# A change to a kernel

A Trainium2 kernel in raw Bass for eight cores. Each change is traced through the code before it is run; then its result is given, and at the end why.

## The inputs

The reference program's inputs, by name, type and shape, before any split over the cores:

~~~text
L0_attn_hidden_states: float32 [8, 512, 128]
L0_attn_Wq: float32 [128, 128]
L0_attn_Wk: float32 [128, 128]
L0_attn_Wv: float32 [128, 128]
L0_attn_Wb: float32 [128, 4]
L0_attn_conv_w_q: float32 [128, 4]
L0_attn_conv_w_k: float32 [128, 4]
L0_attn_conv_w_v: float32 [128, 4]
L0_attn_fir_short_w: float32 [4, 32, 5]
L0_attn_fir_long_w: float32 [4, 32, 64]
L0_attn_mlp_w1: float32 [144, 128]
L0_attn_mlp_b1: float32 [128]
L0_attn_mlp_w2: float32 [128, 4]
L0_attn_mlp_b2: float32 [4]
L0_attn_logit_temp: float32 [1]
L0_attn_conv_res_logit: float32 [4]
L0_attn_rms_w: float32 [32]
L0_attn_Wo: float32 [128, 128]
L0_ffn_W_r: float32 [128, 128]
L0_ffn_W_k: float32 [128, 128]
L0_ffn_W_v: float32 [128, 128]
L0_ffn_mu_r: float32 [128]
L0_ffn_mu_k: float32 [128]
L1_attn_in_proj_w: float32 [512, 128]
L1_attn_conv1d_w: float32 [256, 1, 4]
L1_attn_conv1d_bias: float32 [256]
L1_attn_x_proj_w: float32 [96, 256]
L1_attn_dt_proj_w: float32 [256, 64]
L1_attn_dt_proj_b: float32 [256]
L1_attn_A_log: float32 [256, 16]
L1_attn_D: float32 [256]
L1_attn_conv1db_w: float32 [256, 1, 4]
L1_attn_conv1db_bias: float32 [256]
L1_attn_x_projb_w: float32 [96, 256]
L1_attn_dt_projb_w: float32 [256, 64]
L1_attn_dt_projb_b: float32 [256]
L1_attn_A_b_log: float32 [256, 16]
L1_attn_D_b: float32 [256]
L1_attn_out_proj_w: float32 [128, 256]
L1_attn_fft_conv_w: float32 [512, 512, 5]
L1_attn_fft_conv_b: float32 [512]
L1_ffn_integration_weight: float32 [128]
L1_ffn_mu: float32 [128]
L1_ffn_router_w1: float32 [128, 32]
L1_ffn_router_b1: float32 [32]
L1_ffn_router_w2: float32 [32, 8]
L1_ffn_router_b2: float32 [8]
L1_ffn_halt_w1: float32 [128, 32]
L1_ffn_halt_b1: float32 [32]
L1_ffn_halt_w2: float32 [32, 1]
L1_ffn_halt_b2: float32 [1]
L1_ffn_expert_w1: float32 [8, 256, 64]
L1_ffn_expert_b1: float32 [8, 64]
L1_ffn_expert_w2: float32 [8, 64, 384]
L1_ffn_expert_b2: float32 [8, 384]
L1_ffn_shared_w1: float32 [256, 64]
L1_ffn_shared_b1: float32 [64]
L1_ffn_shared_w2: float32 [64, 384]
L1_ffn_shared_b2: float32 [384]
L1_ffn_shared_weight: float32 []
L1_ffn_refine_w1: float32 [128, 256]
L1_ffn_refine_b1: float32 [256]
L1_ffn_refine_w2: float32 [256, 128]
L1_ffn_refine_b2: float32 [128]
~~~

## The kernel

This version passes the check below. Parts that the changes do not touch are left out, as marked.

~~~python
import concourse.bass as bass
from concourse import mybir
from contextlib import ExitStack
import numpy as np
F32 = mybir.dt.float32
BF16 = mybir.dt.bfloat16
ALU = mybir.AluOpType
ACT = mybir.ActivationFunctionType
AXX = mybir.AxisListType.X
B, L, D = 8, 512, 128
H, DK, CH = 4, 32, 32
NCH = L // CH
FIR_S, FIR_L = 5, 64
NS = 16
NT = L // 128
TAPS = 5
NF = L // 2 + 3
NC = NF + 4
# ... lines 19 to 56 left out
    time = np.stack([np.cos(a), np.sin(a)])[:, :, :NF].reshape(2, NT, 128, NF).transpose(2, 0, 1, 3)
# ... lines 58 to 80 left out
WCOLS = _n
TAT, _n = {}, 0
for _name, _v in shape_tables().items():
    TAT[_name] = (_n, _v.shape[1])
    _n += _v.shape[1]
# ... lines 86 to 91 stand in the diff
class Sems(dict):
    def __init__(self, nc, stack, stage):
        self.nc, self.stack, self.stage = nc, stack, stage
    def __missing__(self, name):
        self[name] = self.stack.enter_context(self.nc.semaphore(f"{self.stage}_{name}"))
# ... lines 97 to 109 left out
    def link(ins):
        n[0] += 1
        ins.then_inc(sem, 1)
        eng.wait_ge(sem, n[0])
    return link
class Mem:
    def __init__(self, nc, ctx):
        sb = lambda n, s, d=F32: ctx.enter_context(nc.sbuf_tensor(n, s, d))
# ... lines 118 to 124 stand in the diff
        self.small = sb("small", [128, 128])
        self.inp_basis = sb("inp_basis", [128, 256])
        self.ones = sb("ones_mean", [128, 128])[:, :]
        self.x = sb("x", [128, L])
        self.hp = sb("h_padded", [128, PAD + L])
        self.work = sb("work", [128, 83, L])
        self.xd, self.hd = self.work[:, 80, :], self.work[:, 81, :]
        self.qkvw = self.work[:, 73:76, :].rearrange("p q (j n) -> p q j n", j=4)
        self.rows = nc.dram_tensor("scan_rows", (4, 128, 2 * L), F32)
# ... lines 134 to 142 left out
        self.ps = [ctx.enter_context(nc.psum_tensor(f"ps{i}", [128, 512], F32)) for i in range(8)]
    def W(self, name):
        a, n = WAT[name]
        return self.w[:, a:a + n]
    def T(self, name):
        a, n = TAT[name]
        return self.t[:, a:a + n]
    def s(self, i):
        return self.work[:, i, :]
# ... lines 152 to 156 left out
        self.m, self.h_no, self.L, self.NT = m, h, L // 2, NT // 2
        self.cols = slice(self.L * h, self.L * h + self.L)
        self.ones, self.small, self.sel, self.W, self.T = m.ones, m.small, m.sel, m.W, m.T
        self.xd, self.hd = m.xd[:, self.cols], m.hd[:, self.cols]
        self.ps = [m.ps[4 * h + i % 4][:, 0:self.L] for i in range(8)]
    def s(self, i):
        return self.m.work[:, i, self.cols]
SM = {"temp": 0, "res": 1, "pconst": 5, "sw": 21, "omsw": 22, "A": 23, "one_mu_r": 87, "one_mu_k": 88}
COMPUTE = ("tensor", "vector", "scalar", "gpsimd")
def emit(eng, parts):
    due = [(next(p, None), i, p) for i, p in enumerate(parts)]
    due = [x for x in due if x[0] is not None]
    while due:
        _, i, p = due.pop(due.index(min(due, key=lambda x: x[:2])))
# ... lines 171 to 178 left out
        for i, (start, (_, progs)) in enumerate(self.stages):
# ... lines 180 to 195 left out
def stage_sems(nc, stack, stream, count):
    if "gpsimd" not in stream.engines or len(stream.stages) == 1:
        return [Sems(nc, stack, name) for _, (name, _) in stream.stages]
    pools = [[stack.enter_context(nc.semaphore(f"pool{side}_{i}")) for i in range(count)] for side in range(2)]
# ... lines 200 to 213 left out
def ln_tensor(nc, pe, S, m, x, scr, banks, loaded=0):
# ... lines 215 to 223 left out
def ln_vector(nc, v, S, m, x, h, scr, banks):
    yield 1
    v.wait_ge(S["ln_mean"], 1)
    nc.vector.tensor_tensor(m.s(scr[0]), x, m.ps[banks[0]][:, :], ALU.subtract).then_inc(S["ln_centred"], 1)
# ... lines 228 to 245 left out
def load_all(sp, m, d):
    two = lambda slot: m.work[:, slot:slot + 2, :].rearrange("p a n -> p (a n)")
    n = m.loads
    sp.dma_start(m.x[:, :], d["x"].rearrange("o c t -> (o c) t")).then_inc(n["x"], 16)
    sp.dma_start(prep_of(m)[:, 0:640], d["prep"]).then_inc(n["prep"], 16)
    sp.dma_start(m.work[:, TAPS_AT:TAPS_AT + 3, :], d["taps"].rearrange("p (a n) -> p a n", a=3)).then_inc(n["taps"], 16)
    sp.dma_start(m.t[:, :], d["tab"]).then_inc(n["tables"], 16)
    at = WAT["fir_l"][0]
    for j in range(SHIFTS):
        src = d["w"][:, at + SHIFTS - 1 - j:at + FIR_L - j].rearrange("(q c) k -> c q k", q=4)
        sp.dma_start(raw_taps(m)[32 * j:32 * j + 32, :, 0:FIR_L - SHIFTS + 1], src).then_inc(n["tap_weights"], 16)
    sp.dma_start(m.w[:, 0:W_FIRST], d["w"][:, 0:W_FIRST]).then_inc(n["w_first"], 16)
    sp.dma_start(two(BASIS_AT)[:, 0:768], d["basis"]).then_inc(n["basis"], 16)
    sp.dma_start(m.fw, d["fw"].rearrange("p (t k n) -> p t k n", t=TAPS, k=4)).then_inc(n["taps_fft"], 16)
    sp.dma_start(m.w[:, W_FIRST:], d["w"][:, W_FIRST:]).then_inc(n["w_rest"], 16)
    sp.dma_start(m.dft, d["time"].rearrange("p (a t n) -> p a t n", a=2, t=NT)).then_inc(n["dft"], 16)
    sp.dma_start(m.inv[:, :, :], d["inv"].rearrange("p (a n) -> p a n", a=4)).then_inc(n["inverse_dft"], 16)
def constants(nc, m):
    prep, sm = prep_of(m), m.small
    AT = 45
    def vector(v, S):
        yield AT
        link = linker(v, S["chain"])
# ... lines 269 to 291 left out
        pc = sm[:, 5:21].rearrange("p (h k) -> p h k", k=4)[:, :, 0]
# ... lines 293 to 308 left out
    def tensor(pe, S):
# ... lines 310 to 318 left out
        rates = sm[:, 23:87].rearrange("p (a g r) -> p a g r", a=4, r=4)
        for b in range(4):
            for r in range(4):
                last = nc.tensor.matmul(m.ps[5][32 * r:32 * r + 32, 16 * b:16 * b + 16], m.T("ident")[:, 32 * b:32 * b + 32], rates[:, :, :, r], start=True, stop=True)
        last.then_inc(S["decay_rows"], 1)
# ... lines 324 to 330 stand in the diff
QN, KN, KB, VS, VB, BETA = 3, 4, 5, 6, 8, 9
RQ, RK, KBT, VT, KT = 10, 13, 11, 12, 13
NAT, ATT_ST = 15, 19
XST, ZST, XTST, ST_ALL, WST = 0, 1, 2, 4, 10
# ... lines 335 to 351 left out
def l0_inputs(nc, m, d):
    vs = m.work[:, VS:VS + 2, :].rearrange("p a n -> p (a n)")[:, 64:64 + L]
    def sync(sp, S):
        yield 0
        load_all(sp, m, d)
        sp.wait_ge(m.marks["values"], 1)
        padded = m.work[:, VS:VS + 2, :].rearrange("p a n -> p (a n)")
        for q in range(4):
            for j in range(SHIFTS):
                first = 64 - REACH - j
                sp.dma_start(shifted_values(m)[32 * j:32 * j + 32, q, :], padded[32 * q:32 * q + 32, first:first + REACH + L]).then_inc(m.loads["shifted"], 16)
    def tap_weights(g, S):
# ... lines 364 to 367 left out
        for q in range(4):
            nc.gpsimd.tensor_tensor(stacked_taps(m)[:, q, :, :], m.T("ident_st").unsqueeze(1).to_broadcast([128, FIR_GROUPS, 32]),
                                    weights[:, q, :].unsqueeze(2).to_broadcast([128, FIR_GROUPS, 32]), ALU.mult).then_inc(m.marks["tap_weights"], 1)
    def tensor(pe, S):
# ... lines 372 to 385 left out
        for i, slot in enumerate((0, 1)):
            pe.wait_ge(S["squares"], i + 1)
            nc.tensor.matmul(m.ps[1 + i][:, :], m.T("head_ones"), m.s(slot), start=True, stop=True).then_inc(S["norms"], 1)
# ... lines 389 to 411 left out
    def vector(v, S):
        yield 0
        link = linker(v, S["chain"])
# ... lines 415 to 421 left out
        for t in ln_vector(nc, v, S, m, m.x[:, :], m.h, (0, 1, 2), (0, 1)):
            yield t
            if t == 7:
                v.wait_ge(m.loads["prep"], 16)
                v.wait_ge(m.loads["taps"], 16)
                for p in range(3):
                    nc.vector.tensor_tensor(m.qkvw[:, p, :, :], prep_of(m)[:, 128 * p:128 * p + 128].unsqueeze(1).to_broadcast([128, 4, 128]),
                                            m.work[:, TAPS_AT + p, :].rearrange("p (j n) -> p j n", j=4), ALU.mult).then_inc(S["qkvw"], 1)
# ... lines 430 to 450 left out
def l0_delta(nc, m):
# ... lines 452 to 474 left out
    def tensor(pe, S):
# ... lines 476 to 532 left out
        for g in range(2):
            pe.wait_ge(S["rest"], g + 1)
# ... lines 535 to 557 left out
    def vector(v, S):
        yield 0
        link = linker(v, S["link"])
# ... lines 561 to 578 left out
            link(nc.vector.tensor_tensor(ch(m.s(XST)[:, gc]), ch(m.s(ZST)[:, gc]), gmask("ident_st"), ALU.add))
            nc.vector.transpose(m.s(XTST)[:, gc], m.s(XST)[:, gc]).then_inc(S["xt"], 1)
        for i, s in enumerate(LEVELS):
            yield T_LEVEL[i]
            for g in range(2):
# ... lines 584 to 586 left out
                nc.vector.tensor_tensor(ch(m.s(ZST)[:, gc]), ch(m.s(WST)[:, gc]), gmask("ident_st"), ALU.add).then_inc(S["z_plus"], 1)
# ... lines 588 to 596 left out
        for g in range(2):
            v.wait_ge(S["axr"], g + 1)
            nc.vector.scalar_tensor_tensor(R[:, :, gcol(g)], halves(AXR_PS[g]), high, R[:, :, gcol(g)], ALU.mult, ALU.add).then_inc(S["rest"], 1)
        yield T_WU
        yield T_KWU
        for g in range(2):
# ... lines 603 to 605 left out
            nc.vector.scalar_tensor_tensor(ch(m.s(XTST)[:, gc]), ch(m.s(XST)[:, gc]), -1.0, gmask("ident_st"), ALU.mult, ALU.add).then_inc(S["pt"], 1)
        for g in range(2):
# ... lines 608 to 611 left out
            nc.vector.tensor_tensor(m.s(ZST)[:, gc], m.s(QN)[:, gc], m.s(XST)[:, gc], ALU.subtract).then_inc(S["g_st"], 1)
# ... lines 613 to 623 left out
    def scalar(a, S):
        yield 0
        for g in range(2):
            a.wait_ge(S["nat"], g + 1)
            nc.scalar.activation(m.s(ATT_ST)[:, gcol(g)], halves(GRAM_PS[g])[:, 0, :], ACT.Copy).then_inc(S["att_sb"], 1)
        yield T_AXR
        for g in range(2):
            a.wait_ge(S["xr"], g + 1)
            nc.scalar.activation(XR[:, :, gcol(g)], halves(XR_PS[g]), ACT.Copy, scale=low).then_inc(S["xr_sb"], 1)
        yield T_WU
        for g in range(2):
            a.wait_ge(S["wu"], g + 1)
            nc.scalar.activation(WU[:, :, gcol(g)], halves(WU_PS[g]), ACT.Copy).then_inc(S["wu_sb"], 1)
        yield T_KWU
        for g in range(2):
            a.wait_ge(S["pt"], g + 1)
            n0, n1 = GRP * g, min(GRP * g + GRP, NCH - 1)
            nc.scalar.activation(m.s(ST_ALL)[:, 32 * n0 + 32:32 * n1 + 32], halves(KWU_PS[g])[:, 1, 0:32 * (n1 - n0)], ACT.Copy).then_inc(S["ku_sb"], 1)
        for g in range(2):
            a.wait_ge(S["g_st"], g + 1)
            nc.scalar.activation(m.s(AU)[:, gcol(g)], halves(AWU_PS[g])[:, 1, :], ACT.Copy).then_inc(S["au_sb"], 1)
        a.wait_ge(S["fir_pe"], 1)
        nc.scalar.activation(m.s(FL), m.ps[FIR_PS][:, :], ACT.Copy)
    def gpsimd(g_, S):
        yield 0
        g_.wait_ge(S["att_sb"], 2)
        nc.gpsimd.tensor_tensor(ch(m.s(ATT_ST)), ch(m.s(ATT_ST)), st_over_chunks(m.T("causal_st")), ALU.mult).then_inc(S["attn"], 1)
    return "delta", {"tensor": tensor, "vector": vector, "scalar": scalar, "gpsimd": gpsimd}
def l0_gate(nc, m):
# ... lines 653 to 662 left out
    def tensor(pe, S):
# ... lines 664 to 675 left out
        for h in range(4):
            yield 16 + 2.2 * h
            if h == 0:
                pe.wait_ge(S["stats"], 4)
            bank = m.ps[3 + h]
            nc.tensor.matmul(bank[:, :], m.W("W1s")[:, 128 * h:128 * h + 128], m.s(ST), start=False, stop=True).then_inc(S["hid"], 1)
# ... lines 682 to 691 left out
            last = nc.tensor.transpose(m.ps[1][0:16, 128 * t:128 * t + 128], pr[:, 16 * t:16 * t + 16], m.T("ident"))
# ... lines 693 to 695 left out
        for k in range(4):
            nc.tensor.matmul(m.ps[PB[k]][:, :], m.T("prob_sel")[0:16, 128 * k:128 * k + 128], m.s(PRT)[0:16, :], start=True, stop=True).then_inc(S["prob_bc"], 1)
        yield 42
        pe.wait_ge(S["o_sq"], 1)
        nc.tensor.matmul(m.ps[1][:, :], m.T("head_mean"), m.s(T1), start=True, stop=True).then_inc(S["o_ms"], 1)
# ... lines 701 to 703 left out
    def scalar(a, S):
# ... lines 705 to 711 left out
        nc.scalar.activation(m.s(ST)[0:16, :], m.ps[0][0:16, :], ACT.Copy).then_inc(S["stats"], 1)
        nc.scalar.activation(m.s(ST)[64:80, :], m.ps[1][0:16, :], ACT.Copy).then_inc(S["stats"], 1)
        nc.scalar.activation(m.s(ST)[96:112, :], m.ps[2][0:16, :], ACT.Sqrt, scale=32.0).then_inc(S["stats"], 1)
# ... lines 715 to 724 left out
        nc.scalar.activation(m.s(PRT)[0:16, :], m.ps[1][0:16, :], ACT.Copy).then_inc(S["probs_sb"], 1)
# ... lines 726 to 733 left out
    def vector(v, S):
        yield 0
        link = linker(v, S["chain"])
# ... lines 737 to 740 left out
        v.wait_ge(S["stats"], 3)
        nc.vector.tensor_tensor(m.s(ST)[32:48, :], m.ps[2][0:16, :], m.s(M2)[0:16, :], ALU.subtract).then_inc(S["stats"], 1)
# ... lines 743 to 747 left out
        nc.vector.tensor_tensor(j4(lg), j4(lg), b16(mx), ALU.subtract).then_inc(S["shifted"], 1)
# ... lines 749 to 753 left out
        pc = m.small[:, 5:21].unsqueeze(1).to_broadcast([128, 4, 16])
        t16 = lambda ap: ap.rearrange("p (t k) -> p t k", t=4)
        nc.vector.scalar_tensor_tensor(t16(pr), t16(pr), 1.0 - 2.0 * 0.08, pc, ALU.mult, ALU.add).then_inc(S["probs"], 1)
# ... lines 757 to 759 left out
        for k in range(1, 4):
# ... lines 761 to 763 left out
            add = nc.vector.tensor_tensor(m.s(O), m.s(O), m.s(T2), ALU.add)
# ... lines 765 to 775 left out
def l0_ffn(nc, m):
    R, K, K2 = 3, 4, 5
    def tensor(pe, S):
# ... lines 779 to 781 left out
        for i in range(2):
            nc.tensor.matmul(m.ps[2 + i][:, :], m.mixw[:, 2 * i, :], m.h, start=True, stop=False)
            nc.tensor.matmul(m.ps[2 + i][:, :], m.mixw[:, 2 * i + 1, :], m.hp[:, PAD - 1:PAD - 1 + L], start=False, stop=True).then_inc(S["rk"], 1)
# ... lines 785 to 807 left out
    return "ffn", {"tensor": tensor, "vector": vector, "scalar": scalar}
C_PC = 3
C_ZS, C_ROWS = 8, 10
C_X1 = (4, 5, 6, 7)
# ... lines 812 to 818 stand in the diff
def channel_spectra(m):
    return m.work[:, C_YQ:C_YQ + 3, :].rearrange("p a n -> p (a n)")[:, 0:4 * YW].rearrange("p (k n) -> p k n", k=4)
C_TH = (2, 32)
ROW_ORDER = [2 * e + k for k in range(2) for e in range(2)]
def load_rows(sp, m, q):
    i, b, buf = ROW_ORDER[q // 4], q % 4, q % len(REPS)
    at = C_ROWS + 2 * i
    src = m.work[32 * b:32 * b + 32, at:at + 2, :].rearrange("p a n -> p (a n)") if q < 4 else m.rows[i, 32 * b:32 * b + 32, :]
    pair = m.work[:, REPS[buf][0]:REPS[buf][1] + 1, :].rearrange("p a n -> p (a n)")
    for r in range(4):
        sp.dma_start(pair[32 * r:32 * r + 32, :], src).then_inc(m.moved[f"in{buf}"], 16)
delta_of = lambda m, i: m.s(C_ROWS + 2 * i)
du_of = lambda m, i: m.s(C_ROWS + 2 * i + 1)
CONV_Q = {"odd": ((3, 4), (0, 1, 2)), "even": ((0, 1, 2), (3, 4))}
UNIT_PS = (6, 7)
def conv_products(m, o, part):
# ... lines 835 to 846 stand in the diff
        y = yq[:, 2 * r:2 * r + 2, :]
        return [(m.combos[:, q, 2 * r:2 * r + 2, :], y[:, :, 2 + off:2 + off + NC], y[:, :, 2 - off:2 - off + NC], op)
                for q, (off, op) in enumerate([(o, op) for op in (ALU.add, ALU.subtract) for o in (1, 2)])]
    def tensor(pe, S):
# ... lines 851 to 865 left out
        def spectrum(i):
            if i >= 2:
                pe.wait_ge(S["spectra"], i - 1)
            for t in range(NT):
                last = nc.tensor.matmul(m.ps[DFT_PS[i]][:, 0:NF], xt4[:, t, 128 * (i % 2):128 * (i % 2) + 128], m.dft[:, i // 2, t, :],
                                        start=(t == 0), stop=(t == NT - 1))
            last.then_inc(S["dft"], 1)
        def x_dbl(e):
            for k in range(2):
                pe.wait_ge(S["x1"], 2 * e + k + 1)
                last = nc.tensor.matmul(m.ps[XDBL_PS[e]][:, :], m.W("xproj")[:, 256 * e + 128 * k:256 * e + 128 * k + 128], m.s(C_X1[2 * e + k]),
                                        start=(k == 0), stop=(k == 1))
            last.then_inc(S["xdbl"], 1)
# ... lines 879 to 904 stand in the diff
        for k in range(2):
            yield 9 + k
            a.wait_ge(S["xz"], k + 1)
            nc.scalar.activation(xp[:, k, 4:4 + L], m.ps[XZ_PS[k]][:, :], ACT.Copy).then_inc(S["xz_used"], 1)
# ... lines 909 to 912 left out
        def x1(i):
            a.wait_ge(S["conv"], i + 1)
            nc.scalar.activation(m.s(C_X1[i]), m.s(C_T + i), ACT.Silu).then_inc(S["x1"], 1)
        def spectrum(i):
            a.wait_ge(S["dft"], i + 1)
# ... lines 918 to 928 stand in the diff
            a.wait_ge(S["sp_exp"], i + 1)
            nc.scalar.activation(m.s(C_T + i), m.s(C_T + i), ACT.Ln, bias=m.small[:, 122:123]).then_inc(S["sp_ln"], 1)
        x1(0)
        a.wait_ge(S["xt"], 1)
        for t in range(2):
            nc.scalar.activation(xt[:, 512 * t:512 * t + 512], m.ps[XT_PS[t]][:, :], ACT.Copy).then_inc(S["xt_sb"], 1)
        x1(1)
        spectrum(0)
        x1(2)
        x_dbl(0)
        spectrum(1)
# ... lines 940 to 955 stand in the diff
    def vector(v, S):
        yield 0
        link = linker(v, S["chain"])
        nc.vector.memset(xp[:, :, 0:4], 0.0)
        link(nc.vector.memset(xp[:, :, 4 + L:8 + L], 0.0))
# ... lines 961 to 974 left out
        def capped(i):
            v.wait_ge(S["dt"], i + 1)
            nc.vector.tensor_scalar(m.s(C_T + i), m.ps[DT_PS[i]][:, :], m.W("dtb")[:, i:i + 1], SP_CAP, ALU.add, ALU.min).then_inc(S["sp_in"], 1)
        def delta_du(i):
            v.wait_ge(S["sp_ln"], i + 1)
            nc.vector.scalar_tensor_tensor(delta_of(m, i), m.ps[DT_PS[i]][:, :], m.W("dtb")[:, i:i + 1], m.s(C_T + i), ALU.add, ALU.max).then_inc(S["delta"], 1)
# ... lines 981 to 987 stand in the diff
        for k in range(2):
            link(nc.vector.tensor_reduce(m.small[:, 100 + k:101 + k], m.s(C_ZS + k), AXX, ALU.max))
        yield 39
        delta_du(0)
# ... lines 992 to 1002 left out
    def sync(sp, S):
        def store(i):
            sp.wait_ge(m.marks["du"], i + 1)
            sp.dma_start(m.rows[i, :, :].rearrange("p (a n) -> p a n", a=2), m.work[:, C_ROWS + 2 * i:C_ROWS + 2 * i + 2, :]).then_inc(m.moved[f"out{i}"], 16)
        yield 40
        sp.wait_ge(m.marks["du"], 1)
        for q in range(4):
            load_rows(sp, m, q)
        yield 43
        for i in range(1, 4):
            store(i)
    def gpsimd(g, S):
        yield 0
# ... lines 1016 to 1028 stand in the diff
    u = m.work[:, C_U:C_U + 4, :]
    xc = lambda o: m.s(C_XC[o])
    sq = xc
    HALF = L // 2 + 1
    DA_PS, B_PS, C_PS, SUM_PS, OUT_PS, POWER_PS = (0, 1), (2, 3), 4, 5, 6, 7
    TILE_COUNT, GROUP = 64, 4
    GROUPS = TILE_COUNT // GROUP
    PHASES = [(k, e) for k in range(2) for e in range(2)]
    def tile_of(i):
        ph, ng, b = i // 16, i % 16 // 4, i % 4
        k, e = PHASES[ph]
        return k, e, ng, b
    rep_no = lambda i: 4 * (i // 16) + i % 4
    last_tile = lambda q: 16 * (q // 4) + 12 + q % 4
# ... lines 1043 to 1051 stand in the diff
    CONV, CHAN, TIME = 0, 8, 12
    width = {"conv": NC, "chan": L, "time": HALF}
    bank = lambda i: m.ps[UNIT_PS[i % 2]]
    def products(i):
        kind, a, b = units[i]
        if kind == "conv":
            return conv_products(m, a, b)
        if kind == "chan":
            return [(xc(k)[:, 128 * a:128 * a + 128], m.inv[:, k, :]) for k in range(4)]
        c, r = a // 2, a % 2
        odd = b == "odd"
# ... lines 1063 to 1074 stand in the diff
    stat = lambda what, k: area[:, 8 * what + k:8 * what + k + 1]
    c_copied = lambda i: i % GROUP == 2 and i // GROUP + 1 < GROUPS
    def operands(unit, first, end):
# ... lines 1078 to 1083 stand in the diff
        scalar = [[("leave", u_) for u_ in range(len(units))], [(w, p) for p in p2 for w in ("tanh", "gate")], [("square", p) for p in p2],
                  [(w, k) for k in range(2) for w in ("log", "mag")], [("rstd", k) for k in range(2)], [("branch", k) for k in range(2)]]
        pool = [[("join", p) for p in range(8)], [("xc", p) for p in p2], [("rates", k) for k in range(2)]]
        vector, tensor = [[("stats", k) for k in range(2)]], [[("power", k) for k in range(2)], [("project", k) for k in range(2)]]
        after = {("leave", u_): [("unit", u_)] for u_ in range(len(units))}
        for p in p2:
            after[("join", p)], after[("join", 4 + p)] = [("leave", late("conv", p))], [("leave", late("time", p))]
            after[("tanh", p)], after[("gate", p)], after[("xc", p)] = [("join", p)], [("tanh", p)], [("gate", p)]
# ... lines 1092 to 1095 left out
        for k in range(2):
            after[("power", k)] = [("square", 2 * k + 1), ("leave", len(units) - 1)] + [("log", 0)] * k
            for a, b in (("log", "power"), ("mag", "log"), ("stats", "mag"), ("rstd", "stats"), ("rates", "rstd"), ("branch", "rates"), ("project", "branch")):
                after[(a, k)] = [(b, k)]
        after[("project", 0)] += [("leave", len(units) - 1)]
        takes = {"leave": 0.4, "square": 0.62, "tanh": 0.64, "gate": 0.64, "log": 0.64, "mag": 0.64, "rstd": 0.4, "branch": 0.64,
                 "join": 1.6, "xc": 1.25, "power": 0.0, "rates": 0.5, "stats": 0.0, "project": 0.0}
# ... lines 1103 to 1109 stand in the diff
                pieces.append(x)
                spent += cost(x)
                if closes(x):
                    ended[("unit", x[0])] = i
            at["pieces"].append(pieces)
# ... lines 1115 to 1130 left out
    at = plan()
    def sync(sp, S):
        yield 0
        for q in range(4, 4 * len(PHASES)):
            if q == 4:
                for i in range(1, 4):
                    sp.wait_ge(m.moved[f"out{i}"], 16)
# ... lines 1138 to 1152 stand in the diff
            if g:
                pe.wait_ge(S["c_sb"], g)
            nc.tensor.matmul(m.ps[C_PS][:, :], m.sel[0:96, 4 + ng, :], pc[0:96, e, :], start=True, stop=True).then_inc(S["c_rows"], 1)
        def skip(k):
            pe.wait_ge(S["skip"], k + 1)
            if k:
                pe.wait_ge(S["y"], 1)
            nc.tensor.matmul(m.ps[SUM_PS][:, :], m.T("ident"), m.s(C_ACC + k), start=True, stop=False)
        def project(k, what, first=False, last=False):
# ... lines 1162 to 1168 left out
                last = nc.tensor.matmul(m.ps[POWER_PS][:, :], m.T("ident"), sq(2 * k + j), start=(j == 0), stop=(j == 1))
            last.then_inc(S["power"], 1)
        def add(g):
            if g in (0, GROUPS // 2):
                skip(int(g > 0))
            for i in range(GROUP * g, GROUP * g + GROUP):
                if i < TILE_COUNT - 1:
                    pe.wait_ge(S["hc"], i + 1)
# ... lines 1177 to 1179 left out
                nc.tensor.matmul(m.ps[SUM_PS][q, :], m.T("ident_st"), hc(i), start=False, stop=(i % 32 >= 28)).then_inc(S["summed"], 1)
        b_rows(0)
        c_rows(0)
        for i in range(TILE_COUNT):
# ... lines 1184 to 1187 left out
            for unit, first, end in at["pieces"][i]:
                kind = units[unit][0]
                if first == 0 and unit >= 2:
                    pe.wait_ge(S["unit_out"], unit - 1)
                if kind == "chan":
                    pe.wait_ge(S["xc"], end)
                if kind == "time":
                    pe.wait_ge(S["unit_out"], CHAN + end)
# ... lines 1196 to 1198 left out
                if end == len(ps):
                    last.then_inc(S["unit"], 1)
# ... lines 1201 to 1216 left out
    def scalar(a, S):
        yield 0
        def c_copy(g):
            a.wait_ge(S["c_rows"], g + 1)
            if g >= 2:
                a.wait_ge(S["hc"], GROUP * (g - 1))
            nc.scalar.activation(m.s(C_CREP + g % 2), m.ps[C_PS][:, :], ACT.Copy).then_inc(S["c_sb"], 1)
        def leave(i):
            kind, p, b = units[i]
            w = width[kind]
            a.wait_ge(S["unit"], i + 1)
# ... lines 1228 to 1230 left out
            elif b == "odd":
                out = m.s(C_TH[p % 2])[:, 0:w]
                if kind == "conv" and p >= 2:
                    a.wait_ge(S["xc"], p - 1)
                if kind == "time":
                    a.wait_ge(S["xc"], 4)
# ... lines 1237 to 1242 left out
            nc.scalar.activation(out, bank(i)[:, 0:w], ACT.Identity if bias else ACT.Copy, **bias).then_inc(S["unit_out"], 1)
        def tanh(p):
            a.wait_ge(S["combined"], p + 1)
            nc.scalar.activation(m.s(C_TH[p % 2]), xc(p), ACT.Tanh, scale=0.5).then_inc(S["tanh"], 1)
# ... lines 1247 to 1260 left out
        def rstd(k):
            a.wait_ge(S["stats"], k + 1)
# ... lines 1263 to 1265 left out
        def branch(k):
            a.wait_ge(S["rates"], k + 1)
            nc.scalar.activation(sq(2 * k), sq(2 * k), ACT.Identity, bias=stat(6, k), scale=stat(4, k)).then_inc(S["branch"], 1)
        do = {"leave": leave, "tanh": tanh, "gate": gate, "square": square, "log": log, "mag": mag, "rstd": rstd, "branch": branch}
        for i in range(TILE_COUNT):
            k, e, ng, b = tile_of(i)
            if i >= 2:
                a.wait_ge(S["h"], i - 1)
            if ng == 0:
                a.wait_ge(*loaded(i))
            c = 16 * b + 4 * (2 * e + k) + ng
            nc.scalar.activation(da_of(i)[:, :], m.s(pair_of(i)[0]), ACT.Exp, scale=m.a_rep[:, c:c + 1]).then_inc(S["da"], 1)
            if i == 0:
                c_copy(0)
            if c_copied(i):
                c_copy(i // GROUP + 1)
            for what, which in at["scalar"][i]:
                do[what](which)
# ... lines 1284 to 1305 stand in the diff
            s = slice(None) if e == 0 else slice(None, None, -1)
            nc.vector.tensor_tensor_scan(h_of(i)[:, s], da_of(i)[:, s], dbu_of(i)[:, s], 0.0, ALU.mult, ALU.add).then_inc(S["h"], 1)
            if i == HALF_SUM:
                v.wait_ge(S["summed"], TILE_COUNT // 2)
                nc.vector.tensor_tensor(m.s(C_ACC), m.s(C_ZS), m.ps[SUM_PS][:, :], ALU.mult).then_inc(S["y"], 1)
            for _, k in at["vector"][i]:
# ... lines 1312 to 1314 left out
                nc.vector.bn_aggr(area[:, k:k + 9:8], area[:, 64 + 8 * k:70 + 8 * k]).then_inc(S["stats"], 1)
        last = TILE_COUNT - 1
# ... lines 1317 to 1319 left out
        nc.vector.tensor_tensor(hc(last), h_of(last), m.s(C_CREP + (GROUPS - 1) % 2), ALU.mult).then_inc(S["hc_last"], 1)
        v.wait_ge(S["summed"], TILE_COUNT)
# ... lines 1322 to 1324 left out
    def gpsimd(g, S):
        yield 0
        link = linker(g, S["pool_chain"])
        def combine(j):
            unit = (CONV, TIME)[j // 4] + 2 * (j % 4) + 1
            kind, p, _ = units[unit]
            odd, out = m.s(C_TH[p % 2]), xc(p)
            plus, minus = (ALU.add, ALU.subtract) if kind == "conv" or p % 2 else (ALU.subtract, ALU.add)
            low = 3 if kind == "conv" else 1
            g.wait_ge(S["unit_out"], unit + 1)
# ... lines 1335 to 1337 left out
            nc.gpsimd.tensor_tensor(out[:, 0:HALF], out[:, 0:HALF], odd[:, 0:HALF], plus).then_inc(S["combined"], 1)
        def finish(p):
            g.wait_ge(S["gated"], p + 1)
            nc.gpsimd.tensor_tensor(xc(p), xc(p), m.s(C_TH[p % 2]), ALU.mult).then_inc(S["xc"], 1)
        def rates(k):
            g.wait_ge(S["rstd"], k + 1)
            nc.gpsimd.tensor_tensor(stat(4, k), stat(3, k), sm[:, 114 + k:115 + k], ALU.mult)
            link(nc.gpsimd.tensor_tensor(stat(5, k), stat(3, k), sm[:, 118 + k:119 + k], ALU.mult))
# ... lines 1346 to 1351 stand in the diff
                g.wait_ge(S["h"], i + 1)
                g.wait_ge(S["c_sb"], i // GROUP + 1)
# ... lines 1354 to 1359 stand in the diff
MASK, WGT, RF, HID, HM = DWORK, DWORK + 4, DWORK + 6, DWORK + 7, DWORK + 12
INT, VEL, HALT = DWORK + 16, DWORK + 17, DWORK + 18
SG, SA, SPT, XM, ACCV, TA = DWORK + 19, DWORK + 22, DWORK + 25, DWORK + 28, DWORK + 29, DWORK + 30
TILES = 4
D_LN = (XM, ACCV, TA)
def mask(m, i):
    return m.s(MASK + i // 2).bitcast(BF16)[:, m.L * (i % 2):m.L * (i % 2) + m.L]
def l1_route(nc, m):
    NT, L = m.NT, m.L
# ... lines 1369 to 1377 left out
    def tensor(pe, S):
# ... lines 1379 to 1390 left out
            last = nc.tensor.transpose(m.ps[6][0:32, 128 * t:128 * t + 128], pk[:, 32 * t:32 * t + 32], m.T("ident"))
        last.then_inc(S["routes"], 1)
        pe.wait_ge(S["routes_sb"], 2)
        for r in range(2):
            nc.tensor.matmul(m.ps[(7, 5)[r]][:, :], m.T("wsel")[0:32, 128 * r:128 * r + 128], m.s(RF)[0:32, :], start=True, stop=True).then_inc(S["w_bc"], 1)
# ... lines 1396 to 1402 left out
    def scalar(a, S):
# ... lines 1404 to 1413 left out
        nc.scalar.activation(m.s(RF)[0:32, :], m.ps[6][0:32, :], ACT.Copy).then_inc(S["routes_sb"], 1)
        nc.scalar.activation(rb[0:32, :], m.ps[6][0:32, :], ACT.Copy).then_inc(S["routes_sb"], 1)
        yield 20
        for i in range(8):
            a.wait_ge(S["mask"], i + 1)
            nc.scalar.activation(mask(m, i), mask_bank(i)[:, :], ACT.Copy).then_inc(S["mask_sb"], 1)
    def vector(v, S):
        yield 0
        yield from ln_vector(nc, v, S, m, m.xd, m.hd, D_LN, (5, 6))
        link = linker(v, S["chain"])
# ... lines 1424 to 1428 left out
        nc.vector.tensor_tensor(e8(lg), e8(lg), b8(mx), ALU.subtract).then_inc(S["shifted"], 1)
# ... lines 1430 to 1451 left out
def l1_steps(nc, m):
# ... lines 1453 to 1455 left out
    bank = lambda i: m.ps[i % TILES]
    HALT_TILE = 5
    outs = [[(w, s) for w in kinds for s in range(3)] for kinds in ("bg", "bag")]
    before = (0, len(outs[0]))
# ... lines 1460 to 1462 left out
    def tensor(pe, S):
        for it in range(2):
# ... lines 1465 to 1476 left out
            nc.tensor.matmul(bank(HALT_TILE)[:, :], m.W("hw2"), m.s(HID), start=True, stop=True).then_inc(S["halt_lin"], 1)
# ... lines 1478 to 1497 left out
    def scalar(a, S):
        for it in range(2):
            yield T0[it]
            for i in range(5):
                a.wait_ge(S["hid"], 5 * it + i + 1)
                nc.scalar.activation(m.s(HID + i), bank(i)[:, :], ACT.Gelu, bias=m.W("m1b") if i == 0 else m.W("e1b")[:, i - 1:i]).then_inc(S["gelu"], 1)
            yield T0[it] + 9
            a.wait_ge(S["halt_lin"], it + 1)
            nc.scalar.activation(m.s(HALT), bank(HALT_TILE)[:, :], ACT.Tanh, bias=m.small[:, 113:114], scale=0.5).then_inc(S["halt"], 1)
# ... lines 1507 to 1515 left out
            for i, (what, s) in enumerate(outs[it]):
                if what != "b":
# ... lines 1518 to 1520 left out
                    nc.scalar.activation(m.s(place[what] + s), bank(i)[:, :], ACT.Tanh, scale=0.5, **bias).then_inc(S["sig"], 1)
    def vector(v, S):
        link = linker(v, S["chain"])
        bias = lambda s: m.W("s2b")[:, 1:2] if s == 0 else m.small[:, 125:126]
        for it in range(2):
# ... lines 1526 to 1528 left out
            nc.vector.tensor_scalar(m.s(XM), m.s(INT), m.W("mu"), None, ALU.subtract).then_inc(S["xm"], 1)
# ... lines 1530 to 1541 left out
            def capped(s):
                v.wait_ge(S["ctrl"], before[it] + s + 1)
                nc.vector.tensor_scalar(m.s(SPT + s), bank(s)[:, :], bias(s), SP_CAP, ALU.add, ALU.min).then_inc(S["sp_in"], 1)
            yield t_out(it, 0) + 0.5
            capped(0)
            for s in range(3):
# ... lines 1548 to 1551 left out
                nc.vector.scalar_tensor_tensor(m.s(SPT + s), bank(s)[:, :], bias(s), m.s(SPT + s), ALU.add, ALU.max).then_inc(S["softplus"], 1)
# ... lines 1553 to 1576 left out
def l1_refine(nc, m, out_dram):
# ... lines 1578 to 1592 left out
    def vector(v, S):
        yield 0
        nc.vector.tensor_tensor(m.s(RES), m.xd, m.hd, ALU.add).then_inc(S["res"], 1)
# ... lines 1596 to 1600 left out
        nc.vector.tensor_tensor(m.xd, m.s(OUT), m.s(RES), ALU.add).then_inc(S["done"], 1)
    def sync(sp, S):
        yield 8
        sp.wait_ge(S["done"], 1)
        sp.dma_start(out_dram[:, :, m.cols].rearrange("o c t -> (o c) t"), m.xd).then_inc(m.m.stores[m.h_no], 16)
        sp.wait_ge(m.m.stores[m.h_no], 16)
    return f"refine{m.h_no}", {"tensor": tensor, "vector": vector, "scalar": scalar, "sync": sync}
def fold_weights(nc, m, d):
    rows = lambda r: m.fw[:, :, r, :]
# ... lines 1610 to 1632 left out
        nc.scalar.activation(tap(2), tap(2), ACT.Copy, scale=2.0)
# ... lines 1634 to 1653 left out
def lay_out(inputs, np):
# ... lines 1655 to 1657 left out
    C = lambda n: g["L1_attn_" + n]
    E = lambda n: g["L1_ffn_" + n]
    z = lambda *s: np.zeros(s, np.float32)
    rows = lambda a: np.tile(np.reshape(a, (1, -1)), (128, 1))
# ... lines 1662 to 1678 left out
    both = lambda a, b: np.stack([C(a), C(b)])
# ... lines 1680 to 1747 left out
~~~

## The check

Each version is built for the chip and then run in the instruction-level simulator with its race detector on. The run must end, and the outputs must be finite and agree with the reference within bounds. A version can fail by a data race, a semaphore race, a deadlock, NaN or inf, wrong values, a read of memory that it has not written, or a refusal by the build. The simulator fills memory that was never written with NaN and refuses most reads of bytes that still belong to an earlier tile.

## Change 1, to the kernel above

~~~diff
--- before.py
+++ after.py
@@ -86,6 +86,7 @@
 TCOLS = _n
 LOADS = ("x", "prep", "taps", "tables", "tap_weights", "w_first", "w_rest", "basis", "taps_fft", "edges", "dft", "inverse_dft", "shifted")
 W_FIRST = WAT["inp"][0]
+EARLY = ((0, 4), (1, 6))
 REPS = ((73, 74), (76, 77), (78, 79), (81, 82), (10, 11), (12, 13), (14, 15), (16, 17))
 MOVES = tuple(f"out{i}" for i in range(4)) + tuple(f"in{i}" for i in range(len(REPS)))
 MARKS = ("du", "values", "tap_weights")
@@ -118,7 +119,6 @@
         self.w = sb("weights", [128, WCOLS])
         self.t = sb("tables", [128, TCOLS])
         self.sel = sb("selectors", [128, 16, 128], BF16)
-        self.minus = sb("minus_identity", [128, 32], BF16)
         self.a_rep = sb("decay_rates", [128, 64])
         self.inv = sb("dft_chan_inv", [128, 4, 512])
         self.mixw = sb("token_mix_w", [128, 4, 128])
@@ -324,7 +324,6 @@
     def gpsimd(g, S):
         yield 0
         g.wait_ge(m.loads["tables"], 16)
-        nc.gpsimd.tensor_scalar(m.minus[:, :], m.T("ident_st"), -1.0, None, ALU.mult)
         nc.gpsimd.tensor_copy(m.sel[:, 0:8, :].rearrange("p q (r c) -> p (q r) c", c=32), m.T("ident_st").unsqueeze(2).to_broadcast([128, 32, 32]))
         nc.gpsimd.tensor_copy(m.sel[:, 8:16, :].rearrange("p n (e c) -> p (n e) c", e=2), m.T("ident")[:, 0:16].unsqueeze(2).to_broadcast([128, 16, 64]))
     return "consts", {"vector": vector, "scalar": scalar, "tensor": tensor, "gpsimd": gpsimd}
@@ -812,7 +811,7 @@
 SKIP = 29
 C_XT, C_XP, C_T = 18, 20, 23
 C_ACC = 33
-C_CREP, C_H, C_DBU, C_HC = 0, (4, 5, 31, 80), ((22, 75), (6, 7)), 23
+C_CREP, C_H, C_DBU, C_HC = 0, (4, 5, 31, 80), (22, 75, 6, 7), 23
 C_XC = (18, 19, 20, 21)
 C_YQ, C_U = 35, 35
 YW = NC + 4
@@ -835,12 +834,21 @@
     yq, col = channel_spectra(m), slice(128 * o, 128 * o + 128)
     near = lambda q, k: m.combos[:, q - 1, k, :] if q else yq[:, k, 2:2 + NC]
     return [(m.fw[:, (2, 1, 0, 3, 4)[q], k, col], near(q, k)) for k in range(4) for q in CONV_Q[part][k // 2]]
+def row_parts(nc, m, e):
+    pc = m.work[0:32, C_PC, :].bitcast(BF16).rearrange("p (e n) -> p e n", e=2)[:, e, :]
+    below = lambda q: m.work[32 * q:32 * q + 32, C_PC, :].bitcast(BF16).rearrange("p (e n) -> p e n", e=2)[:, e, :]
+    full, rest, mid = x_dbl_of(m, e)[0:32, :], m.mixw[0:32, :, :].rearrange("p a n -> p (a n)"), m.inp_basis[0:32, :].bitcast(BF16)
+    yield nc.gpsimd.tensor_copy(pc, full)
+    yield nc.gpsimd.tensor_tensor(rest, full, pc, ALU.subtract)
+    yield nc.gpsimd.tensor_copy(mid, rest)
+    yield nc.gpsimd.tensor_tensor(rest, rest, mid, ALU.subtract)
+    yield nc.gpsimd.tensor_copy(below(1), mid)
+    yield nc.gpsimd.tensor_copy(below(2), rest)
+x_dbl_of = lambda m, e: m.h if e else m.s(C_T + 8)
 def l1_inputs(nc, m):
     XZ_PS, XT_PS, XDBL_PS, DT_PS, DFT_PS = (2, 3, 4, 0), (1, 2), (3, 1), (2, 7, 4, 3), (5, 6, 5, 6)
     xp = m.work[:, C_XP:C_XP + 3, :].rearrange("p a n -> p (a n)")[:, 0:2 * (L + 8)].rearrange("p (k n) -> p k n", k=2)
     xt = m.work[:, C_XT:C_XT + 2, :].rearrange("p a n -> p (a n)")
-    pc = m.work[:, C_PC, :].bitcast(BF16).rearrange("p (e n) -> p e n", e=2)
-    minus, PART_PS = m.minus, (0, 0)
     i4 = [(e, k) for e in range(2) for k in range(2)]
     yq, xt4 = channel_spectra(m), xt.rearrange("p (t c) -> p t c", t=NT)
     def near(r):
@@ -879,26 +887,23 @@
         def dt(e):
             pe.wait_ge(S["xd"], e + 1)
             for i in (2 * e, 2 * e + 1):
-                if i == 3:
-                    pe.wait_ge(S["split"], 3)
-                nc.tensor.matmul(m.ps[DT_PS[i]][:, :], m.W("dtproj")[:, 128 * i:128 * i + 128], m.s(C_T + 8 + e), start=True, stop=True).then_inc(S["dt"], 1)
-        def parts(e):
-            rows, bank = m.T("ident")[0:32, 0:32], m.ps[PART_PS[e]][0:32, :]
-            for j in range(1, 3):
-                pe.wait_ge(S["split"], 3 * e + j)
-                nc.tensor.matmul(bank, rows, m.s(C_T + 8 + e)[0:32, :], start=True, stop=False)
-                nc.tensor.matmul(bank, minus[0:32 * j, :], pc[0:32 * j, e, :], start=False, stop=True).then_inc(S["part"], 1)
+                nc.tensor.matmul(m.ps[DT_PS[i]][:, :], m.W("dtproj")[:, 128 * i:128 * i + 128], x_dbl_of(m, e), start=True, stop=True).then_inc(S["dt"], 1)
         spectrum(0)
         x_dbl(0)
         spectrum(1)
         pe.wait_ge(S["xz_used"], 4)
         dt(0)
-        parts(0)
+        x_dbl(1)
+        dt(1)
         spectrum(2)
-        x_dbl(1)
         spectrum(3)
-        dt(1)
-        parts(1)
+        pe.wait_ge(S["near0"], 1)
+        pe.wait_ge(S["spectra"], 4)
+        pe.wait_ge(S["delta"], 2)
+        for unit, end in EARLY:
+            ps = conv_products(m, 0, ("odd", "even")[unit])
+            for j in range(end):
+                nc.tensor.matmul(m.ps[UNIT_PS[unit]][:, 0:NC], ps[j][0], ps[j][1], start=(j == 0), stop=False)
     def scalar(a, S):
         yield 0
         yield from ln_scalar(nc, a, S, m, (0, 1, 2), (0, 1))
@@ -918,11 +923,7 @@
             nc.scalar.activation(yq[:, i, 2:2 + NF], m.ps[DFT_PS[i]][:, 0:NF], ACT.Copy, scale=(0.5, -0.5)[i // 2]).then_inc(S["spectra"], 1)
         def x_dbl(e):
             a.wait_ge(S["xdbl"], e + 1)
-            nc.scalar.activation(m.s(C_T + 8 + e), m.ps[XDBL_PS[e]][:, :], ACT.Copy).then_inc(S["xd"], 1)
-            nc.scalar.activation(pc[0:32, e, :], m.ps[XDBL_PS[e]][0:32, :], ACT.Copy).then_inc(S["split"], 1)
-        def part(e, j):
-            a.wait_ge(S["part"], 2 * e + j)
-            nc.scalar.activation(pc[32 * j:32 * j + 32, e, :], m.ps[PART_PS[e]][0:32, :], ACT.Copy).then_inc(S["split"], 1)
+            nc.scalar.activation(x_dbl_of(m, e), m.ps[XDBL_PS[e]][:, :], ACT.Copy).then_inc(S["xd"], 1)
         def softplus(i):
             a.wait_ge(S["sp_in"], i + 1)
             nc.scalar.activation(m.s(C_T + i), m.s(C_T + i), ACT.Exp).then_inc(S["sp_exp"], 1)
@@ -940,16 +941,12 @@
         x1(3)
         nc.scalar.preload_act_table_set(LN_EXP)
         softplus(0)
-        part(0, 1)
-        part(0, 2)
+        x_dbl(1)
         softplus(1)
-        spectrum(2)
-        x_dbl(1)
-        spectrum(3)
         softplus(2)
         softplus(3)
-        part(1, 1)
-        part(1, 2)
+        spectrum(2)
+        spectrum(3)
         for k in range(2):
             for e, out in enumerate((C_ACC + k, SKIP + k)):
                 nc.scalar.activation(m.s(out), m.s(C_X1[2 * e + k]), ACT.Copy, scale=m.W("Dp")[:, 2 * e + k:2 * e + k + 1]).then_inc(S["skip"], 1)
@@ -981,7 +978,6 @@
             v.wait_ge(S["delta"], i + 1)
             nc.vector.tensor_tensor(du_of(m, i), delta_of(m, i), m.s(C_X1[i]), ALU.mult).then_inc(m.marks["du"], 1)
         yield 34
-        v.wait_ge(S["x1"], 4)
         capped(0)
         capped(1)
         v.wait_ge(S["xz_used"], 4)
@@ -1016,13 +1012,18 @@
         link = linker(g, S["pool_chain"])
         link(nc.gpsimd.memset(yq[:, :, 0:2], 0.0))
         link(nc.gpsimd.memset(yq[:, :, YW - 2:YW], 0.0))
+        g.wait_ge(S["xd"], 1)
+        for step in row_parts(nc, m, 0):
+            link(step)
         for r in range(2):
             g.wait_ge(S["spectra"], 2 * r + 2)
             y = yq[:, 2 * r:2 * r + 2, :]
             mirror, ends = y[:, :, 2 + NF:6 + NF], y[:, :, 6:2:-1]
             link(nc.gpsimd.tensor_copy(mirror, ends) if r == 0 else nc.gpsimd.tensor_scalar(mirror, ends, -1.0, None, ALU.mult))
             for out, a, b, op in near(r):
-                nc.gpsimd.tensor_tensor(out, a, b, op)
+                last = nc.gpsimd.tensor_tensor(out, a, b, op)
+            if r == 0:
+                last.then_inc(S["near0"], 1)
     return "proj", {"sync": sync, "tensor": tensor, "vector": vector, "scalar": scalar, "gpsimd": gpsimd}
 def l1_core(nc, m):
     pc = m.work[:, C_PC, :].bitcast(BF16).rearrange("p (e n) -> p e n", e=2)
@@ -1043,9 +1044,8 @@
     pair_of = lambda i: REPS[rep_no(i) % len(REPS)]
     loaded = lambda i: (m.moved[f"in{rep_no(i) % len(REPS)}"], 64 * (rep_no(i) // len(REPS) + 1))
     hs = [m.s(i) for i in C_H]
-    both = lambda a, b: m.work[:, a:b + 1:b - a, :]
     hc = lambda i: m.s(C_HC + i % 8)
-    h_of, dbu_of = (lambda i: hs[i % len(hs)]), (lambda i: m.s(C_DBU[i // 2 % 2][i % 2]))
+    h_of, dbu_of = (lambda i: hs[i % len(hs)]), (lambda i: m.s(C_DBU[i % 4]))
     da_of = lambda i: m.ps[DA_PS[i % 2]]
     units = ([("conv", o, part) for o in range(4) for part in ("odd", "even")]
              + [("chan", t, 0) for t in range(NT)] + [("time", j, part) for j in range(4) for part in ("odd", "even")])
@@ -1063,12 +1063,13 @@
         col = 128 * c + 256 * (r != odd)
         return [(u[:, t, col:col + 128], m.dft[:, int(odd), t, 0:HALF]) for t in range(NT)]
     cut = lambda unit, size: [(unit, j, min(j + size, len(products(unit)))) for j in range(0, len(products(unit)), size)]
-    order = [x for i in range(CONV, CHAN) for x in cut(i, 5)]
+    order = [(unit, end, len(products(unit))) for unit, end in EARLY]
+    order += [x for i in range(CONV + len(EARLY), CHAN) for x in cut(i, 5)]
     order += [(CHAN, 0, 2), (CHAN + 1, 0, 2), (CHAN, 2, 3), (CHAN + 1, 2, 3), (CHAN, 3, 4), (CHAN + 1, 3, 4)]
     order += [x for i in range(CHAN + 2, len(units)) for x in cut(i, 2)]
     closes = lambda x: x[2] == len(products(x[0]))
     cost = lambda x: (x[2] - x[1]) * width[units[x[0]][0]]
-    SPECTRAL_END = 48
+    SPECTRAL_END = 45
     HALF_SUM = TILE_COUNT // 2 + 6
     sm = m.small
     area = m.s(DWORK + 33)[:, 256:400]
@@ -1078,6 +1079,8 @@
         kind = units[unit][0]
         free = [("leave", unit - 2)] if first == 0 and unit >= 2 else []
         return free + {"conv": [], "chan": [("xc", end - 1)], "time": [("leave", CHAN + end - 1)]}[kind]
+    ROW_PARTS_AT = (0, 1, 2, 3, 4, 5)
+    LAGS = {"join": 2, "xc": 2, "rates": 2, "leave": 0, "unit": 0, "stats": 1}
     def plan():
         p2 = range(4)
         late = lambda kind, p: {"conv": CONV, "time": TIME}[kind] + 2 * p + 1
@@ -1103,7 +1106,7 @@
         ended, todo, spent, total, slack = {}, list(order), 0, sum(map(cost, order)), 0.0
         at = {engine: [] for engine in ("pieces", "scalar", "pool", "vector", "tensor")}
         for i in range(TILE_COUNT):
-            ready = lambda what: all(ended.get(x, i) < i for x in what)
+            ready = lambda what: all(ended.get(x, i) + LAGS.get(x[0], 0) < i for x in what)
             pieces = []
             while todo and spent + cost(todo[0]) / 2 <= total * min(1, (i + 1) / SPECTRAL_END) and ready(operands(*todo[0])):
                 x = todo.pop(0)
@@ -1138,15 +1141,17 @@
                 for j in range(4):
                     sp.wait_ge(m.moved[f"in{j}"], 64)
             if q >= len(REPS):
-                sp.wait_ge(S["dbu"], last_tile(q - len(REPS)) // 2 + 1)
+                sp.wait_ge(S["dbu"], last_tile(q - len(REPS)) + 1)
                 sp.wait_ge(S["da"], last_tile(q - len(REPS)) + 1)
             load_rows(sp, m, q)
     def tensor(pe, S):
         yield 0
         def b_rows(g):
             _, e, ng, _ = tile_of(GROUP * g)
+            if e:
+                pe.wait_ge(S["row_parts"], 1)
             if g >= 2:
-                pe.wait_ge(S["dbu"], GROUP // 2 * (g - 1))
+                pe.wait_ge(S["dbu"], GROUP * (g - 1))
             nc.tensor.matmul(m.ps[B_PS[g % 2]][:, :], m.sel[0:96, ng, :], pc[0:96, e, :], start=True, stop=True).then_inc(S["b_rows"], 1)
         def c_rows(g):
             _, e, ng, _ = tile_of(GROUP * g)
@@ -1284,22 +1289,20 @@
     def vector(v, S):
         yield 0
         link = linker(v, S["chain"])
-        def dbu(j):
-            _, _, ng, _ = tile_of(2 * j)
-            slots = [pair_of(i)[1] for i in (2 * j, 2 * j + 1)]
-            v.wait_ge(S["b_rows"], 2 * j // GROUP + 1)
+        def dbu(i):
+            _, _, ng, _ = tile_of(i)
+            v.wait_ge(S["b_rows"], i // GROUP + 1)
             if ng == 0:
-                v.wait_ge(*loaded(2 * j))
-                v.wait_ge(*loaded(2 * j + 1))
-            if j >= 2:
-                v.wait_ge(S["h"], 2 * j - 2)
-            nc.vector.tensor_tensor(both(*C_DBU[j % 2]), both(*slots), m.ps[B_PS[2 * j // GROUP % 2]][:, :].unsqueeze(1).to_broadcast([128, 2, L]), ALU.mult).then_inc(S["dbu"], 1)
+                v.wait_ge(*loaded(i))
+            if i >= len(C_DBU):
+                v.wait_ge(S["h"], i - len(C_DBU) + 1)
+            nc.vector.tensor_tensor(dbu_of(i), m.s(pair_of(i)[1]), m.ps[B_PS[i // GROUP % 2]][:, :], ALU.mult).then_inc(S["dbu"], 1)
         dbu(0)
         for i in range(TILE_COUNT):
-            if i % 2 == 0 and i + 2 < TILE_COUNT:
-                dbu(i // 2 + 1)
+            if i + 1 < TILE_COUNT:
+                dbu(i + 1)
             _, e, _, _ = tile_of(i)
-            v.wait_ge(S["dbu"], i // 2 + 1)
+            v.wait_ge(S["dbu"], i + 1)
             v.wait_ge(S["da"], i + 1)
             if i >= len(hs):
                 v.wait_ge(S["hc"], i - len(hs) + 1)
@@ -1346,6 +1349,7 @@
             nc.gpsimd.tensor_tensor(stat(6, k), stat(5, k), stat(0, k), ALU.mult).then_inc(S["rates"], 1)
         for k in range(2):
             nc.gpsimd.tensor_tensor(m.s(C_ACC + k), m.s(C_ACC + k), m.s(SKIP + k), ALU.add).then_inc(S["skip"], 1)
+        parts = row_parts(nc, m, 1)
         do = {"join": combine, "xc": finish, "rates": rates}
         for i in range(TILE_COUNT):
             if i < TILE_COUNT - 1:
@@ -1354,6 +1358,13 @@
                 if i >= 8:
                     g.wait_ge(S["summed"], i - 7)
                 nc.gpsimd.tensor_tensor(hc(i), h_of(i), m.s(C_CREP + i // GROUP % 2), ALU.mult).then_inc(S["hc"], 1)
+            if i in ROW_PARTS_AT:
+                g.wait_ge(S["hc"], i + 1)
+                if i < ROW_PARTS_AT[-1]:
+                    link(next(parts))
+                else:
+                    next(parts).then_inc(S["row_parts"], 1)
+                    g.wait_ge(S["row_parts"], 1)
             for what, which in at["pool"][i]:
                 do[what](which)
     return "scan", {"sync": sync, "tensor": tensor, "vector": vector, "scalar": scalar, "gpsimd": gpsimd}
~~~

### Trace

1. Hunks in order.
- `EARLY = ((0, 4), (1, 6))` is added; the buffer `minus` goes, with its Pool write.
- `C_DBU` becomes flat, (22, 75, 6, 7).
- `row_parts` and `x_dbl_of` are added: the bf16 split moves to GpSimd, using slot 3, `mixw[0:32]` and `inp_basis[0:32]`. The second x_dbl moves from slot 32 to `m.h`.
- PE of `l1_inputs`: `parts` goes; `x_dbl(1)` and `dt(1)` move ahead of `spectrum(2)`; early conv matmuls enter banks 6 and 7.
- ACT: the `part` calls go and the order changes. DVE: the wait on `x1` >= 4 goes.
- Pool: `row_parts` for e=0, then `near0`.
- `l1_core`: single-tile `dbu`, `order` shortened, `SPECTRAL_END` 45, `LAGS`, the `row_parts` semaphore, new `dbu` counts.

2. Operands of `row_parts`. `inp_basis[0:32, :]` is 256 fp32, so 512 bf16; `mixw` flattens to 4*128 = 512 fp32; slot 3 as bf16 is 1024, two halves of 512. All six instructions are Pool copies or subtracts in SBUF, with no PSUM operand. Values: pc = bf16(full), rest = full - pc, mid = bf16(rest), rest -= mid, then partitions 32-63 take mid and 64-95 take rest. This is the three-part sum that `pc[0:96, e, :]` feeds to the selectors. The Trainium skill (GPSIMD engine) warns that one Pool instruction does not wait for another core's part of the previous one. `link(step)` increments and waits after each, so partitions 0-31 are settled before the copy to 32-63 or 64-95.

3. Are `mixw` and `inp_basis` still in use when overwritten? `mixw` is read by PE in `l0_ffn`. Pool waits `g.wait_ge(S["xd"], 1)`; `xd` follows `xdbl`, a later PE matmul, and matmuls complete in program order. The readers of `inp_basis` are in lines left out. By name it feeds the input projections, which PE issues ahead of `x_dbl(0)`. Nothing printed reads either afterwards.

4. Slot 31 is x_dbl(0). ACT writes it and Pool reads it after `xd` 1. It is also `C_H[2]`, written by scan tile 2. Could that overtake Pool? Pool's part is linked ahead of `near0`; PE waits on `near0`, then issues `b_rows(0)`; DVE's `dbu(0)` waits on `b_rows`. The same chain orders slot 3, half 0, before `b_rows(0)` and `c_rows(0)`.

5. `m.h` for e=1. ACT writes it after `xdbl` 2. PE reads `m.h` for the projections earlier on its queue, so `xdbl` 2 covers them. Pool reads `m.h[0:32]` again at scan tiles 0, 1 and 3, after ACT completed `xd` 2; `spectra` 4, a later ACT increment, is waited on by both Pool and PE. No printed line of the scan writes `m.h`.

6. Half 1 of slot 3. Phases run e = 0, 1, 0, 1, so e=1 starts at group 4. `b_rows(4)` waits `row_parts` >= 1, incremented by the sixth step at tile 5. `c_rows(4)` has no `row_parts` wait of its own; it relies on following a `b_rows` with e=1 on PE. The calls are in lines left out, though `b_rows(0)` precedes `c_rows(0)`. Pool reaches tile 5 needing `hc` 6 only from itself, `h` 6, `c_sb` 2 and `unit_out` 2, none of which needs group 4. No cycle arises.

7. PSUM banks in `l1_inputs`. `dt(0)` writes banks 2 and 7. `x_dbl(1)` writes bank 1, used by XT_PS[0]; ACT copies xt out ahead of `x1(1)`, and `x_dbl(1)` waits `x1` 4. `dt(1)` writes bank 4, covered by `xz_used` 4, and bank 3, which held x_dbl(0). The removed wait `split` >= 3 covered readers of bank 3. The only reader now is ACT's first `xd` copy, and `xd` 2 covers it.

8. The removed `v.wait_ge(S["x1"], 4)`. `capped(i)` overwrites slot 23+i, which `x1(i)` reads. `capped(0)` and `capped(1)` wait for dt 1 and 2, which follow `x_dbl(0)` with its wait on `x1` 2. `capped(2)` and `capped(3)` wait for dt 3 and 4, behind `x_dbl(1)` with its wait on `x1` 4. All four overwrites are ordered.

9. Cycle test. ACT: `softplus(0)` needs `sp_in` 1, from dt 1. `x_dbl(1)` then gives `xd` 2, so PE gives dt 3 and 4, so `softplus(1..3)` can run, then `spectrum(2)` and `spectrum(3)`. PE's `spectrum(3)` waits only `spectra` 2. The final PE waits are `near0` (spectra 2 and the row parts), `spectra` 4 and `delta` 2. DVE never waits for those early matmuls. Lines 992-1002, with the later `capped` calls, are left out.

10. Early matmuls. Odd products go k=0: q 3,4; k=1: q 3,4; then 3+3, ten in all; the first 4 use k 0,1. Even: 3+3+2+2; the first 6 use k 0,1. Near r=0 fills exactly `combos[:, :, 0:2]`, and the q=0 slices reach column 6+NF, the linked mirror. `near0` sits on the last of the four Pool writes, and each core takes instructions in order. Bank 6 was DFT_PS[3], read until `spectra` 4; bank 7 was DT_PS[1], read until `delta` 2. No other printed access touches 6 or 7 before the units continue. `order` resumes at (0, 4, 10) and (1, 6, 10); the Trainium skill (PSUM) says a matmul without the first flag adds where bits are set. The start flag of the resumed pieces is in lines left out, but the five-product cuts already had non-zero `first`.

11. Does PE see folded `m.fw` this early? Most of the writer `fold_weights` and any stage ordering are left out. `MARKS` has no fold mark, so the ordering cannot be read from printed lines. This stays open.

12. `dbu`. dbu(4) waits `h` 1, tile 0's scan having read slot 22; dbu(63) waits `h` 60, and DVE has issued scan 61. `b_rows(2)` waits `dbu` 4, `b_rows(15)` waits 56: all of group 13. The reload for q=8 replaces buffer 0, last tile 12, and waits 13. Slots 6 and 7 were X1, read by ACT's skip copies: dbu(2) is issued after scan 0, which waited `da` 1, later on ACT.

13. Plan. Total cost is 70*263 + 16*512 + 32*257 = 34826, so 774 per tile; the first piece needs 789, so it starts at tile 1. Lags only postpone items. Whether all fit in 64 tiles is checked in lines left out; ending at 45 instead of 48 leaves more room.

14. No printed line gives a fault. The riskiest new access is the early conv matmul into banks 6 and 7, closed by `near0`, `spectra` 4 and `delta` 2. The residual doubt is the unseen ordering of the folded taps, which would be a data race. The forecast is a pass.

Verdict before the run: it passes the check (chance of passing: 77 in 100).

### Result

The version passed the check. It also gave the right result on a Trainium2 chip.

## Why change 1 passed

A near version failed with a data race:

~~~text
RaceCondition: Serialization hazard (Pool instruction with Q7 core 2 writing SBUF partitions 32-47 then Pool instruction with Q7 core 0 writing SBUF partitions 32-47): the earlier instruction is Pool instruction #41 and engine Pool is only synchronized with Pool instructions through #40 when the current instruction issues; two Q7 cores both reading, or both writing, the same 16 SBUF partitions at the same time can corrupt data and hang the Pool engine (seen on trn2 hardware). Make the Pool engine wait for the earlier instruction's completion before it issues the current one.
Earlier instruction:
[cut]
~~~

From that version to this one:

~~~diff
--- before.py
+++ after.py
@@ -1149,4 +1149,6 @@
         def b_rows(g):
             _, e, ng, _ = tile_of(GROUP * g)
+            if e:
+                pe.wait_ge(S["row_parts"], 1)
             if g >= 2:
                 pe.wait_ge(S["dbu"], GROUP * (g - 1))
@@ -1357,9 +1359,11 @@
                     g.wait_ge(S["summed"], i - 7)
                 nc.gpsimd.tensor_tensor(hc(i), h_of(i), m.s(C_CREP + i // GROUP % 2), ALU.mult).then_inc(S["hc"], 1)
-            for part in ((next(parts, None),) if i in ROW_PARTS_AT else ()):
-                if i == ROW_PARTS_AT[-1]:
-                    part.then_inc(S["row_parts"], 1)
+            if i in ROW_PARTS_AT:
+                g.wait_ge(S["hc"], i + 1)
+                if i < ROW_PARTS_AT[-1]:
+                    link(next(parts))
                 else:
-                    link(part)
+                    next(parts).then_inc(S["row_parts"], 1)
+                    g.wait_ge(S["row_parts"], 1)
             for what, which in at["pool"][i]:
                 do[what](which)
~~~

The weakest place is the second `row_parts`, which GpSimd now runs between scan tiles. Its fifth step, `yield nc.gpsimd.tensor_copy(below(1), mid)`, writes from partition 32, so its core 0 writes partitions 32-47. The `hc(i)` multiply just before it starts at partition 0, so there core 2 writes partitions 32-47. Program order does not hold one core back for another, as the Trainium skill (GPSIMD engine) also states.

The near version linked the parts to one another but had no wait between the `hc` multiply and the part. Its message names exactly core 2, then core 0, both writing 32-47, with the queue synchronized only through #40 when #41 is the earlier one. The pair is likely `hc(4)` and the fifth part, since the message is cut before it names them.

The passing version adds `g.wait_ge(S["hc"], i + 1)` ahead of each part. In the other direction `link(next(parts))` drains each of the first five. After the sixth, which writes partitions 64-95, `g.wait_ge(S["row_parts"], 1)` drains it before any later full-height Pool write. In `l1_inputs` the linked memsets and `link(step)` do the same for the first call. The deciding rule, that two cores must not write the same 16 partitions at once, comes from the message.

The trace in hindsight. The forecast was right, but step 2, which decided the Pool side, tested only the links between the parts. It cited the warning about cores and never set the `hc` multiply beside `below(1)` or `below(2)`, nor counted cores from the start partition. Step 6 used `hc` 6 only in a cycle test. Step 14 ranked the early conv matmuls as riskiest and left this pair out.

Step 5 is false: "Pool reads `m.h[0:32]` again at scan tiles 0, 1 and 3". Only the first two steps read `full`, at tiles 0 and 1; the fourth subtracts `mid` from `rest`.

Steps 3, 9, 10, 11 and 13 leaned on left-out lines. The pass settles, for the build and simulator, the folded-taps order left open in step 11, the resumed start flags and the plan's fit.

To carry over. When a GpSimd instruction whose operand starts at partition 32 or 64 is placed among full-height GpSimd instructions, count the cores from each start partition and check for a completion wait both before and after it, not only between the inserted steps.
